# Softmax probability split moved ahead of the PE transpose, with high and low parts packed into two value matmuls over the full partition height

A Trainium2 kernel in raw Bass, reviewed for correctness before it was run.

## The reference

~~~python
import numpy as np
import jax
import jax.numpy as jnp
def _softmax(x, axis=-1):
    return jax.nn.softmax(x, axis=axis)
def _gelu(x):
    return jax.nn.gelu(x, approximate=True)
def _silu(x):
    return jax.nn.silu(x)
def _sigmoid(x):
    return jax.nn.sigmoid(x)
def _layernorm(x, axis=-1, eps=1e-05):
    m = jnp.mean(x, axis=axis, keepdims=True)
    v = jnp.var(x, axis=axis, keepdims=True)
    return (x - m) / jnp.sqrt(v + eps)
def _scatter_add(tgt, idx, src, axis=0):
    return tgt.at[idx].add(src)
def _segment_sum(src, seg, n):
    return jax.ops.segment_sum(src, seg, n)
kernel_name = 'mk_xattn_seq_d1_seqx_r2_b31990'
def setup_inputs(seed: int=0):
    np.random.seed(seed)
    _w = jnp.asarray
    def _rec_inputs():
        import jax
        import jax.numpy as jnp
        _rk = jax.random.key(seed)
        x = -0.0003929 + 0.9999 * jax.random.normal(jax.random.fold_in(_rk, 1), (4, 2048, 512), jnp.float32)
        _lenS = 2048 - jax.random.randint(jax.random.fold_in(_rk, 7), (4,), 0, max(1, 2048 // 4) + 1, jnp.int32)
        _lenS2 = 77 - jax.random.randint(jax.random.fold_in(_rk, 8), (4,), 0, max(1, 77 // 4) + 1, jnp.int32)
        _ctx_768P = jax.random.normal(jax.random.fold_in(_rk, 11), (4, 16, 384), jnp.float32)
        _ctx_768c = jax.random.dirichlet(jax.random.fold_in(_rk, 511), 0.3 * jnp.ones((16,), jnp.float32), (4, 77))
        _ctx_768t = jnp.einsum('bsk,bkd->bsd', _ctx_768c, _ctx_768P)
        _ctx_768t = _ctx_768t * jax.lax.rsqrt(jnp.mean(jnp.square(_ctx_768t)) + 1e-12) * 0.953939
        ctx_768 = -5.15168e-05 + 0.999825 * (_ctx_768t + 0.3 * jax.random.normal(jax.random.fold_in(_rk, 611), (4, 77, 384), jnp.float32))
        return (x, ctx_768)
    x, ctx_768 = _rec_inputs()
    def _L0_xattn_setup():
        import jax, jax.numpy as jnp
        import numpy as np
        D_TEXT, D_AUDIO, D_HID = (512, 384, 512)
        EPS = 1e-05
        def layer_norm(x, gamma, beta):
            mu = jnp.mean(x, axis=-1, keepdims=True)
            var = jnp.mean(jnp.square(x - mu), axis=-1, keepdims=True)
            return (x - mu) * jax.lax.rsqrt(var + EPS) * gamma + beta
        key = jax.random.key(seed)
        ks = jax.random.split(key, 8)
        B, L, S = (16, 512, 1024)
        def xavier(k, shape):
            bound = np.sqrt(6.0 / (shape[0] + shape[1]))
            return jax.random.uniform(k, shape, jnp.float32, -bound, bound)
        return {'H_l': jax.random.normal(ks[0], (B, L, D_TEXT), jnp.float32), 'H_a': jax.random.normal(ks[1], (B, S, D_AUDIO), jnp.float32), 'W_text': xavier(ks[2], (D_TEXT, D_HID)), 'b_text': jnp.zeros((D_HID,), jnp.float32), 'W_audio': xavier(ks[3], (D_AUDIO, D_HID)), 'b_audio': jnp.zeros((D_HID,), jnp.float32), 'W_out': xavier(ks[4], (D_HID, D_HID)), 'b_out': jnp.zeros((D_HID,), jnp.float32), 'g1': jnp.ones((D_HID,), jnp.float32), 'beta1': jnp.zeros((D_HID,), jnp.float32), 'g2': jnp.ones((D_HID,), jnp.float32), 'beta2': jnp.zeros((D_HID,), jnp.float32), 'g_out': jnp.ones((D_HID,), jnp.float32), 'beta_out': jnp.zeros((D_HID,), jnp.float32)}
    _L0_xattn_all = _L0_xattn_setup()
    _L0_xattn_in = {k: v for k, v in _L0_xattn_all.items() if k in ('W_text', 'b_text', 'W_audio', 'b_audio', 'W_out', 'b_out', 'g1', 'beta1', 'g2', 'beta2', 'g_out', 'beta_out')}
    del _L0_xattn_all
    return {'x': x, 'ctx_768': ctx_768, 'L0_xattn_W_text': _L0_xattn_in['W_text'], 'L0_xattn_b_text': _L0_xattn_in['b_text'], 'L0_xattn_W_audio': _L0_xattn_in['W_audio'], 'L0_xattn_b_audio': _L0_xattn_in['b_audio'], 'L0_xattn_W_out': _L0_xattn_in['W_out'], 'L0_xattn_b_out': _L0_xattn_in['b_out'], 'L0_xattn_g1': _L0_xattn_in['g1'], 'L0_xattn_beta1': _L0_xattn_in['beta1'], 'L0_xattn_g2': _L0_xattn_in['g2'], 'L0_xattn_beta2': _L0_xattn_in['beta2'], 'L0_xattn_g_out': _L0_xattn_in['g_out'], 'L0_xattn_beta_out': _L0_xattn_in['beta_out']}
def reference(x, ctx_768, L0_xattn_W_text, L0_xattn_b_text, L0_xattn_W_audio, L0_xattn_b_audio, L0_xattn_W_out, L0_xattn_b_out, L0_xattn_g1, L0_xattn_beta1, L0_xattn_g2, L0_xattn_beta2, L0_xattn_g_out, L0_xattn_beta_out):
    import jax
    import jax.numpy as jnp
    def _L0_xattn_ref(H_l, H_a, W_text, b_text, W_audio, b_audio, W_out, b_out, g1, beta1, g2, beta2, g_out, beta_out):
        import jax, jax.numpy as jnp
        import numpy as np
        D_TEXT, D_AUDIO, D_HID = (512, 384, 512)
        EPS = 1e-05
        def layer_norm(x, gamma, beta):
            mu = jnp.mean(x, axis=-1, keepdims=True)
            var = jnp.mean(jnp.square(x - mu), axis=-1, keepdims=True)
            return (x - mu) * jax.lax.rsqrt(var + EPS) * gamma + beta
        text_p = jnp.einsum('bld,dh->blh', H_l, W_text) + b_text
        audio_p = jnp.einsum('bsd,dh->bsh', H_a, W_audio) + b_audio
        Q = layer_norm(text_p, g1, beta1)
        K = layer_norm(audio_p, g2, beta2)
        V = audio_p
        scale = 1.0 / np.sqrt(D_HID).astype(np.float32)
        scores = jnp.einsum('blh,bsh->bls', Q, K) * scale
        alpha = jax.nn.softmax(scores, axis=-1)
        H_hyper = jnp.einsum('bls,bsh->blh', alpha, V)
        H_hyper = jnp.einsum('blh,hk->blk', H_hyper, W_out) + b_out
        return layer_norm(H_hyper + H_l, g_out, beta_out)
    x = _L0_xattn_ref(x, ctx_768, L0_xattn_W_text, L0_xattn_b_text, L0_xattn_W_audio, L0_xattn_b_audio, L0_xattn_W_out, L0_xattn_b_out, L0_xattn_g1, L0_xattn_beta1, L0_xattn_g2, L0_xattn_beta2, L0_xattn_g_out, L0_xattn_beta_out)
    return x
_drawn_inputs = setup_inputs
def setup_inputs(seed=0):
    import zlib
    import numpy as np
    out = dict(_drawn_inputs(seed))
    spreads = {'L0_xattn_b_text': (0.0, 0.431),
     'L0_xattn_b_audio': (0.0, 0.1),
     'L0_xattn_b_out': (0.0, 0.1),
     'L0_xattn_g1': (1.0, 0.2),
     'L0_xattn_beta1': (0.0, 0.413),
     'L0_xattn_g2': (1.0, 0.2),
     'L0_xattn_beta2': (0.0, 0.8),
     'L0_xattn_g_out': (1.0, 0.2),
     'L0_xattn_beta_out': (0.0, 0.1)}
    factors = {}
    for name, (base, spread) in spreads.items():
        noise = np.random.default_rng([zlib.crc32(name.encode()), seed]).standard_normal(out[name].shape)
        drawn = base * np.exp(spread * noise) if base else spread * noise
        out[name] = jnp.asarray(drawn.astype(out[name].dtype))
    for name, factor in factors.items():
        out[name] = (out[name] * factor).astype(out[name].dtype)
    return out
~~~

## The kernel before

This version passed the check below.

Parts that the change does not touch are left out, as marked.

~~~python
from contextlib import ExitStack
import concourse.bass as bass
from concourse import mybir
F32 = mybir.dt.float32
F32R = mybir.dt.float32r
ALU = mybir.AluOpType
ACT = mybir.ActivationFunctionType
AX_X = mybir.AxisListType.X
P = 128
EPS = 1e-5
def cross_attention(nc, x, ctx, w_text, b_text, w_audio, b_audio, w_out, b_out,
                    g1, beta1, g2, beta2, g_out, beta_out, out):
    B, L, D = x.shape
    _, S, DA = ctx.shape
    H = w_text.shape[1]
    KD, KA, KH = D // P, DA // P, H // P
    SCALE = float(H) ** -0.5
    assert D == H == 4 * P and DA % P == 0 and S < P
    T = 2
    ROWS = T * P
    STEPS = B * L // ROWS
    PER_BATCH = L // ROWS
    BS = B * S
    KEYS = [(at, min(P, BS - at)) for at in range(0, BS, P)]
    SW = S + 3
    SC = S + 1
    X_AT, X_ROW = 16, D + 32
    B_AT = 512 - P - SW
    QUAD_AT, QUAD_W = B_AT + SW - 1, D + 2
    LIN_B, SCORE_B, NX_B = SW - 1, 0, S
    LIN_A, SCORE_A, NX_A = 0, 1, S + 1
    WIDTH = [SW + D] + [D - k * P + SW for k in range(1, KD)]
    OFFSET = [sum(WIDTH[:k]) for k in range(KD)]
    Y_AT = [OFFSET[0] + SW] + OFFSET[1:]
    COLS = sum(WIDTH)
    FEAT_AT = [OFFSET[0]] + [OFFSET[k] + D - k * P for k in range(1, KD)]
    SCORE_AT = [FEAT_AT[0] + SCORE_B] + [FEAT_AT[k] + SCORE_A for k in range(1, KD)]
    LIN_AT = [FEAT_AT[0] + LIN_B] + [FEAT_AT[k] + LIN_A for k in range(1, KD)]
    NX_AT = [FEAT_AT[0] + NX_B] + [FEAT_AT[k] + NX_A for k in range(1, KD)]
    with ExitStack() as stack:
        def sb(name, shape, dt=F32):
            return stack.enter_context(nc.sbuf_tensor(name, shape, dt))
        def sem(name):
            return stack.enter_context(nc.semaphore(name))
        psT = stack.enter_context(nc.psum_tensor("psT", [P, 512], F32))
        psY = stack.enter_context(nc.psum_tensor("psY", [P, T, 1024], F32))
        psE = stack.enter_context(nc.psum_tensor("psE", [P, 512], F32))
        psO = stack.enter_context(nc.psum_tensor("psO", [P, 512], F32))
        psD = stack.enter_context(nc.psum_tensor("psD", [P, 512], F32))
        B_BANK = (psY[:, 0, 0:512], psY[:, 1, 0:512])
        A_BANK = (psY[:, 0, 512:1024], psY[:, 1, 512:1024])
        ident = sb("ident", [P, P])
        proj_hi = sb("proj_hi", [P, B, COLS], F32R)
        proj_lo = sb("proj_lo", [P, B, COLS], F32R)
        val_hi = sb("val_hi", [P, B, H], F32R)
        val_lo = sb("val_lo", [P, B, H], F32R)
        score_c = sb("score_c", [P, B, SC])
        score_d = psD[:, 0:BS].rearrange("p (b s) -> p b s", b=B)
        floor = psD[:, BS:BS + 2 * T]
        gain = sb("gain", [P, H])
        shift = sb("shift", [P, H])
        neg_half = sb("neg_half", [P, 4])
        xs_rows = sb("xs", [P, B, T, X_ROW])
        xs = xs_rows[:, :, :, X_AT:X_AT + D]
        x_hi = sb("x_hi", [P, 2, T, D], F32R)
        x_lo = sb("x_lo", [P, 2, T, D], F32R)
        sc = sb("sc", [P, B, T, SC])
        sc_part = sb("sc_part", [P, T, SC])
        stat = sb("stat", [P, B, 2 * T])
        stat_eps = sb("stat_eps", [P, B, 2 * T])
        rstd = sb("rstd", [P, B, 2 * T])
        logits = sb("logits", [P, 2, T, S])
        neg_max = sb("neg_max", [P, B, T])
        prob = sb("prob", [P, 2, T, S])
        prob_sum = sb("prob_sum", [P, B, T])
        inv_sum = sb("inv_sum", [P, B, T])
        prob_hi = sb("prob_hi", [S, 2, T * P], F32R)
        prob_lo = sb("prob_lo", [S, 2, T * P], F32R)
        hid = sb("hid", [P, 2, T, H])
        shift2 = sb("shift2", [P, B, T])
        zs = sb("zs", [P, B, T, H])
        waste_dve = sb("waste_dve", [P, 4, H + 32], mybir.dt.bfloat16)
        waste_act = sb("waste_act", [P, 2, H], mybir.dt.bfloat16)
        VECS = (g1, g2, beta2, b_audio, beta1, b_text)
        vec_rows = sb("vec_rows", [len(VECS) * KH, P])
        vec_cols = sb("vec_cols", [P, len(VECS) * KH])
        g1s = vec_cols[:, 0:KH]
        bt_rows = sb("bt_rows", [P, H])
# ... lines 89 to 116 left out
        kSqSum = borrow(0, BS)
        kT = borrow(1, KH * BS).rearrange("p (k n) -> p k n", k=KH)
        mean_of = borrow(1, P)
        mean_r = kg_hi[:, 0, 0:P]
        ones = borrow(1, P)
        diag = borrow(1, BS)
        assert len(KEYS) <= KA
        vb_hi = wa[:, 0:len(KEYS), :].bitcast(F32R)
        wt = xs_rows[:, 0:2, :, X_AT:X_AT + D].rearrange("p b t d -> p (b t) d")
        wo = xs_rows[:, 2:4, :, X_AT:X_AT + D].rearrange("p b t d -> p (b t) d")
        assert KH * D == B * H
        wtT_hi, wtT_lo = val_hi, val_lo
        wt_loaded = [sem(f"wt_loaded{k}") for k in range(KD)]
        wa_loaded = sem("wa_loaded")
        wo_loaded = [sem(f"wo_loaded{n}") for n in range(2)]
        ctx_loaded, vec_loaded = sem("ctx_loaded"), sem("vec_loaded")
        bt_loaded, bo_loaded = sem("bt_loaded"), sem("bo_loaded")
        gs_loaded, t_copied = sem("gs_loaded"), sem("t_copied")
        mean_r_ready = sem("mean_r_ready")
        ident_ready, ones_ready, gain_ready = sem("ident_ready"), sem("ones_ready"), sem("gain_ready")
        cxT_psum, cxT_ready = sem("cxT_psum"), sem("cxT_ready")
# ... lines 138 to 154 left out
        W_BANK = (psT[:], B_BANK[0], psD[:], psO[:])
        V_BANK = (A_BANK[0], A_BANK[1], B_BANK[1], psE[:])
        VAL_BANK = (psT[:], B_BANK[0], A_BANK[1])
        KSQ = (kSq0, A_BANK[1][:, 0:BS], B_BANK[1][:, 0:BS], psE[:, 0:BS])
        M_BANK = (B_BANK[0], A_BANK[0], psO[:], A_BANK[1])
        C_BANK, D_BANK = psE[:], psD[:]
# ... lines 161 to 163 left out
        projB_psum, proj_psum = sem("projB_psum"), sem("proj_psum")
        part_ready, sc_ready, quad_ready = sem("part_ready"), sem("sc_ready"), sem("quad_ready")
        stat_ready = sem("stat_ready")
        rstd_ready = sem("rstd_ready")
        logits_ready = sem("logits_ready")
        max_ready = sem("max_ready")
        prob_ready = sem("prob_ready")
        inv_ready, probT_psum = sem("inv_ready"), sem("probT_psum")
        prob_hi_ready, prob_lo_ready = sem("prob_hi_ready"), sem("prob_lo_ready")
        mix_psum, hid_ready, sq_ready = sem("mix_psum"), sem("hid_ready"), sem("sq_ready")
        shift2_ready = sem("shift2_ready")
        z_ready, zg_ready, out_ready = sem("z_ready"), sem("zg_ready"), sem("out_ready")
        LAST = STEPS - 1
        GAIN_P, SHIFT_P, MIX_P = psT[:], B_BANK[0], A_BANK[1]
        gain_p_ready, shift_p_ready, early_gain, gained_ready, out_tail = sem("gain_p_ready"), sem("shift_p_ready"), sem("early_gain"), sem("gained_ready"), sem("out_tail")
        SEGMENTS = sum(1 for at, w in KEYS for q in range(B) if max(q * S, at) < min((q + 1) * S, at + w))
        f32 = lambda ap: ap.bitcast(F32)
        def pipeline(eng, body, first):
            for b in range(1, B):
                body(b, 0, lambda lag, b=b: b - lag >= 0)
            for k in range(1, first):
                for b in range(B):
                    body(b, k, lambda lag, s=k * B + b: s - lag >= 0)
            with eng.Fori(first, STEPS // B) as i:
                for b in range(B):
                    body(b, i, lambda lag: True)
# ... lines 190 to 198 left out
        def _(sp):
            wt_rows = w_text.rearrange("(k p) h -> p k h", p=P)
            for k in range(2):
                sp.dma_start(wt[:, k, :], wt_rows[:, k, :]).then_inc(wt_loaded[k], 16)
            sp.dma_start(cx, ctx.rearrange("b s d -> s b d")).then_inc(ctx_loaded, 16)
            for k in range(2, KD):
                sp.dma_start(wt[:, k, :], wt_rows[:, k, :]).then_inc(wt_loaded[k], 16)
            sp.dma_start(wa[:], w_audio.rearrange("(k p) h -> p k h", p=P)).then_inc(wa_loaded, 16)
            wo_rows = w_out.rearrange("(k p) h -> p k h", p=P)
            sp.wait_ge(wt_loaded[2], 16)
            for n in range(2):
                sp.dma_start(wo[:, 2 * n:2 * n + 2, :], wo_rows[:, 2 * n:2 * n + 2, :]).then_inc(wo_loaded[n], 16)
            def copy_gram(k):
                at, n = Y_AT[k], D - k * P
                for buf, made in ((proj_hi, g_hi), (proj_lo, g_lo)):
                    sp.wait_ge(made, k + 1)
                    one = f32(buf[:, 0:1, at:at + n])
                    sp.dma_start(f32(buf[:, 1:B, at:at + n]), one.to_broadcast([P, B - 1, n])).then_inc(t_copied, 16)
            def body(b, i, live):
                if live(0):
                    if isinstance(i, int) and i == 0:
                        if b == 0:
                            sp.wait_ge(wtT_psum, KH)
                            sp.wait_ge(lin_ready, 2)
                        if b == 1:
                            copy_gram(0)
                            sp.wait_ge(lin_ready, KD)
                        if b == 2:
                            for k in range(1, KD):
                                copy_gram(k)
                            sp.wait_ge(wo_ready, KH)
                    for t in range(T):
                        wait_if_positive(sp, hid_ready, T, i, T * (b - B) + t + 1)
                        src = x[b, bass.ds(i * ROWS, ROWS), :].rearrange("(p t) d -> p t d", t=T)[:, t, :]
                        sp.dma_start(xs[:, b, t, :], src).then_inc(x_loaded[b][t], 16)
                if isinstance(i, int) and (i, b) == (0, B - 1):
                    sp.wait_ge(m_psum, KD)
                    for n, (at, w) in enumerate(KEYS):
                        for made, src, dst in ((val_hi_ready, f32(vb_hi), val_hi), (val_lo_ready, vbuf, val_lo)):
                            sp.wait_ge(made, n + 1)
                            for q in range(B):
                                lo, hi = max(q * S, at), min((q + 1) * S, at + w)
                                if lo < hi:
                                    sp.dma_start(f32(dst[lo - q * S:hi - q * S, q, :]), src[lo - at:hi - at, n, :]).then_inc(val_placed, 16)
                if live(6):
                    q, j = (b - 6) % B, i + (b - 6) // B
                    wait_if_positive(sp, out_ready, T, i, T * (b - 6) + T)
                    dst = out[q, bass.ds(j * ROWS, ROWS), :].rearrange("(p t) d -> p t d", t=T)
                    sp.dma_start(dst, zs[:, q, :, :]).then_inc(out_stored[q], 16)
            for b in range(B):
                body(b, 0, lambda lag, b=b: b - lag >= 0)
            for b in range(B):
                body(b, 1, lambda lag, b=b: B + b - lag >= 0)
            with sp.Fori(2, STEPS // B) as i:
                for b in range(B):
# ... lines 254 to 256 left out
            for q, t, done, count in ((LAST - 2, 0, out_ready, T * (LAST - 2) + 1), (LAST - 1, 0, out_tail, 1),
                                      (LAST - 1, 1, out_tail, 2), (LAST, 0, out_tail, 3),
                                      (LAST - 2, 1, out_ready, T * (LAST - 2) + 2), (LAST, 1, out_tail, 4)):
                sp.wait_ge(done, count)
                dst = out[q % B, bass.ds(q // B * ROWS, ROWS), :].rearrange("(p t) d -> p t d", t=T)[:, t, :]
                sp.dma_start(dst, zs[:, q % B, t, :]).then_inc(out_stored[q % B], 16)
            for b in range(B):
                sp.wait_ge(out_stored[b], 16 * (PER_BATCH + (1 if b >= B - 3 else 0)))
        @block.gpsimd
        def _(pool):
            nc.gpsimd.memset(ident[:], 1.0).then_inc(pool_own, 1)
            nc.gpsimd.memset(mean_of, 1.0 / H).then_inc(ones_ready, 1)
            nc.gpsimd.memset(ones, 1.0).then_inc(ones_ready, 1)
# ... lines 270 to 285 left out
            def keys_lo(k):
                pool.wait_ge(vT_ready, k + 1)
                pool.wait_ge(vT_hi_ready, k + 1)
                nc.gpsimd.tensor_tensor(vT_lo[:, k, :], vT[:, k, :], f32(vT_hi[:, k, :]), ALU.subtract).then_inc(vT_lo_ready, 1)
            def out_lo(k):
                pool.wait_ge(wo_hi_ready, k + 1)
                nc.gpsimd.tensor_tensor(wo_lo[:, k, :], wo[:, k, :], f32(wo_hi[:, k, :]), ALU.subtract).then_inc(wo_ready, 1)
            keys_lo(0)
            out_lo(0)
# ... lines 295 to 308 left out
            for k in range(KD):
                at = LIN_AT[k]
                nc.gpsimd.tensor_tensor(proj_lo[:, :, at], lin[:, k:k + 1].to_broadcast([P, B]),
                                        f32(proj_hi[:, :, at]), ALU.subtract).then_inc(lin_lo_ready, 1)
            pool.wait_ge(gs_loaded, 32)
            nc.gpsimd.tensor_scalar(gain[:], gain[:], float(H) ** 0.5, 0.0, ALU.mult, ALU.add).then_inc(gain_ready, 1)
            pool.wait_ge(gain_ready, 1)
            def gain_of(b, i, t, lag):
                q = (b - lag) % B
                wait_if_positive(pool, z_ready, T, i, T * (b - lag) + t + 1)
                nc.gpsimd.tensor_tensor(zs[:, q, t, :], zs[:, q, t, :], gain[:], ALU.mult).then_inc(zg_ready, 1)
            def shift_of(b, i, t, lag):
                q = (b - lag) % B
                wait_if_positive(pool, zg_ready, T, i, T * (b - lag) + t + 1)
                nc.gpsimd.tensor_tensor(zs[:, q, t, :], zs[:, q, t, :], shift[:], ALU.add).then_inc(out_ready, 1)
            def body(b, i, live):
# ... lines 325 to 364 left out
        def _(act):
            for n, v in enumerate(VECS):
                act.dma_start(vec_rows[n * KH:(n + 1) * KH, :], v.rearrange("(k p) -> k p", p=P)).then_inc(vec_loaded, 16)
            act.wait_ge(ones_ready, 1)
            nc.scalar.activation(waste_act[:, 0, 0:1], mean_of[:, 0:1], ACT.Exp).then_inc(act_own, 1)
            def load_row(row, v, loaded):
                act.dma_start(row[:], v.rearrange("(a h) -> a h", a=1).to_broadcast([P, H])).then_inc(loaded, 16)
            def text_sum(n, k):
                act.wait_ge(wt_loaded[k], 16)
# ... lines 374 to 376 left out
            def audio(k):
                act.wait_ge(vT_psum, k + 1)
                for dst, made in ((vT, vT_ready), (vT_hi, vT_hi_ready)):
                    nc.scalar.activation(dst[:, k, :], V_BANK[k][:, 0:BS], ACT.Identity,
                                         bias=vec_cols[:, 3 * KH + k:3 * KH + k + 1]).then_inc(made, 1)
            nc.scalar.activation(mean_r, mean_of, ACT.Copy).then_inc(mean_r_ready, 1)
            def out_hi(n):
                act.wait_ge(wo_loaded[n], 16)
                for k in (2 * n, 2 * n + 1):
                    nc.scalar.activation(wo_hi[:, k, :], wo[:, k, :], ACT.Copy).then_inc(wo_hi_ready, 1)
            text_sum(0, 1)
            text_sum(1, 3)
            load_row(bt_rows, b_text, bt_loaded)
            for k in range(KA):
                act.wait_ge(cxT_psum, k + 1)
                nc.scalar.activation(cxT[:, k, :], V_BANK[k][:, 0:BS], ACT.Copy).then_inc(cxT_ready, 1)
            for k in range(KH):
                act.wait_ge(wtT_psum, k + 1)
                nc.scalar.activation(wtT_hi[:, k, :], W_BANK[k], ACT.Copy).then_inc(wtT_hi_ready, 1)
            act.wait_ge(vec_ready, 1)
            audio(0)
# ... lines 398 to 418 left out
            def value_hi(n):
                w = KEYS[n][1]
                act.wait_ge(vmean_ready, n + 1)
                nc.scalar.activation(vb_hi[0:w, n, :], vbuf[0:w, n, :], ACT.Identity, bias=vmean[0:w, 1, n:n + 1]).then_inc(val_hi_ready, 1)
            for k in range(KH):
                act.wait_ge(kn_ready, k + 1)
                nc.scalar.activation(kT[:, k, :], kT[:, k, :], ACT.Identity,
                                     bias=vec_cols[:, 2 * KH + k:2 * KH + k + 1]).then_inc(kT_ready, 1)
                if k >= 1:
                    act.wait_ge(kT_ready, k)
                    nc.scalar.activation(kg_hi[:, k - 1, :], kT[:, k - 1, :], ACT.Copy, scale=g1s[:, k - 1:k]).then_inc(kg_hi_ready, 1)
            act.wait_ge(kT_ready, KH)
            nc.scalar.activation(kg_hi[:, KH - 1, :], kT[:, KH - 1, :], ACT.Copy, scale=g1s[:, KH - 1:KH]).then_inc(kg_hi_ready, 1)
            def hi_part(b, i, t):
                wait_if_positive(act, xT_psum, T, i, T * b + t + 1)
                wait_if_positive(act, proj_psum, T, i, T * (b - 2) + t + 1)
                nc.scalar.activation(x_hi[:, b % 2, t, :], psT[:], ACT.Copy).then_inc(x_hi_ready, 1)
            hi_part(0, 0, 0)
            act.wait_ge(cd_rows_psum, 1)
            nc.scalar.activation(cd_rows[:], C_BANK[0:2, 0:BS], ACT.Copy).then_inc(cd_rows_ready, 1)
            hi_part(0, 0, 1)
            for k in range(KD):
                act.wait_ge(m_psum, k + 1)
                nc.scalar.activation(proj_hi[:, :, SCORE_AT[k]:SCORE_AT[k] + S],
                                     M_BANK[k][:, 0:BS].rearrange("p (b s) -> p b s", b=B), ACT.Copy).then_inc(m_hi, 1)
                if k < len(KEYS):
                    value_hi(k)
# ... lines 446 to 454 left out
                wait_if_positive(act, shift2_ready, 1, i, b - 3)
                stored = i + (b - 4) // B
                if t == 0 and (not isinstance(stored, int) or stored > 0):
                    act.wait_ge(out_stored[q], 16 * stored)
                nc.scalar.activation(zs[:, q, t, :], hid[:, b % 2, t, :], ACT.Identity,
                                     bias=shift2[:, q, t:t + 1], scale=rstd[:, b, T + t:T + t + 1]).then_inc(z_ready, 1)
            def exponentials(b, i):
                q = (b - 2) % B
                wait_if_positive(act, max_ready, 1, i, b - 1)
                wait_if_positive(act, probT_psum, 1, i, b - 3)
                for t in range(T):
                    nc.scalar.activation(prob[:, b % 2, t, :], logits[:, b % 2, t, :], ACT.Exp,
                                         bias=neg_max[:, q, t:t + 1],
                                         accum_out=prob_sum[:, q, t:t + 1]).then_inc(prob_ready, 1)
            def prob_round(b, i):
                wait_if_positive(act, probT_psum, 1, i, b - 1)
                wait_if_positive(act, mix_psum, T, i, T * (b - 4) + T)
                nc.scalar.activation(prob_hi[:, b % 2, :], psE[0:S, 0:T * P], ACT.Copy).then_inc(prob_hi_ready, 1)
            def body(b, i, live):
                if live(0):
                    hi_part(b, i, 0)
                else:
                    params(GAIN_P, gain, x_lo_ready, T * STEPS, gain_p_ready)
                if live(3):
                    square(b, i, 0)
                if live(4):
                    normalise(b, i, 0)
                if live(2):
                    exponentials(b, i)
                if live(0):
                    hi_part(b, i, 1)
                if live(2):
                    prob_round(b, i)
                if live(3):
                    square(b, i, 1)
                if live(4):
                    normalise(b, i, 1)
            def params(where, row, freed, count, made):
                act.wait_ge(freed, count)
                nc.scalar.activation(where, row[:], ACT.Copy).then_inc(made, 1)
            pipeline(act, body, 1)
            END = STEPS // B
            params(SHIFT_P, shift, quad_ready, T * LAST + 1, shift_p_ready)
            normalise(1, END, 0)
            exponentials(1, END)
            prob_round(1, END)
            square(1, END, 0)
            square(1, END, 1)
            normalise(1, END, 1)
            for t in range(T):
                square(2, END, t)
        @block.vector
        def _(dve):
            own = [0]
            def link(ins):
                own[0] += 1
                ins.then_inc(dve_own, 1)
                dve.wait_ge(dve_own, own[0])
            def centre_text(n):
# ... lines 514 to 516 left out
                link(nc.vector.tensor_scalar(sums[:, k:k + 1], sums[:, 8 + k:9 + k], -1.0 / H, None, ALU.mult))
                nc.vector.tensor_scalar(wt[:, k, :], wt[:, k, :], sums[:, k:k + 1], None, ALU.add).then_inc(wc_ready, 1)
                dve.wait_ge(act_own, n + 2)
                nc.vector.tensor_scalar(wt[:, k + 1, :], wt[:, k + 1, :], sums[:, k + 1:k + 2], None, ALU.add).then_inc(wc_ready, 1)
            centre_text(0)
            centre_text(1)
            dve.wait_ge(vec_psum, 1)
            nc.vector.tensor_copy(vec_cols[:], psE[:, 0:len(VECS) * KH]).then_inc(vec_ready, 1)
            for k in range(KH):
                dve.wait_ge(wtT_hi_ready, k + 1)
                nc.vector.tensor_tensor(wtT_lo[:, k, :], W_BANK[k], f32(wtT_hi[:, k, :]), ALU.subtract).then_inc(wtT_lo_ready, 1)
            dve.wait_ge(bt_loaded, 16)
            link(nc.vector.reduce_sum(sums[:, 4:5], bt_rows[:], axis=AX_X))
            link(nc.vector.tensor_scalar(sums[:, 5:6], sums[:, 4:5], -1.0 / H, None, ALU.mult))
            nc.vector.tensor_scalar(bt_rows[:], bt_rows[:], sums[:, 5:6], None, ALU.add).then_inc(bc_ready, 1)
            dve.wait_ge(vec_ready, 1)
            nc.vector.scalar_tensor_tensor(cd_cols[:, :, 0], vec_cols[:, 5 * KH:6 * KH], sums[:, 5:6], g1s, ALU.add, ALU.mult).then_inc(cd_cols_ready, 1)
            nc.vector.tensor_scalar(cd_cols[:, :, 1], vec_cols[:, 4 * KH:5 * KH], SCALE, None, ALU.mult).then_inc(cd_cols_ready, 1)
            def linear(k):
                nc.vector.tensor_tensor_reduce(out=waste_dve[:, k, 0:H], in0=wt[:, k, :], in1=bt_rows[:], scale=2.0, scalar=0.0,
# ... lines 537 to 548 left out
            def lo_part(b, i, t):
                wait_if_positive(dve, x_hi_ready, T, i, T * b + t + 1)
                nc.vector.tensor_tensor(x_lo[:, b % 2, t, :], psT[:], f32(x_hi[:, b % 2, t, :]),
                                        ALU.subtract).then_inc(x_lo_ready, 1)
            dve.wait_ge(mean_psum, 1)
            for k in range(KH):
                nc.vector.tensor_tensor(kT[:, k, :], vT[:, k, :], A_BANK[0][:, 0:BS], ALU.subtract).then_inc(kc_ready, 1)
            t_lo(0)
            for k in range(1, KH):
                dve.wait_ge(ksq_ready, k + 1)
                if k > 1:
                    dve.wait_ge(ksqsum_ready, k - 1)
                nc.vector.tensor_tensor(kSqSum, kSq0 if k == 1 else kSqSum, KSQ[k], ALU.add).then_inc(ksqsum_ready, 1)
            link(nc.vector.memset(kvar[:], 1.0))
            t_lo(1)
# ... lines 564 to 570 left out
            for n in range(2):
                nc.vector.tensor_copy(pick[:, n, :], ident[0:2, n:n + 1].to_broadcast([2, P])).then_inc(pick_ready, 1)
            dve.wait_ge(lin_ready, KD)
            nc.vector.tensor_tensor_reduce(out=waste_dve[:, 0, 0:H], in0=bt_rows[:], in1=bt_rows[:], scale=1.0, scalar=0.0,
# ... lines 575 to 580 left out
            def value(n):
# ... lines 582 to 585 left out
                dve.wait_ge(val_ready, n + 1)
                nc.vector.tensor_scalar(vmean[0:w, 1, n:n + 1], vmean[0:w, 0, n:n + 1], -1.0 / H, None, ALU.mult).then_inc(vmean_ready, 1)
            def value_lo(n):
                w = KEYS[n][1]
                dve.wait_ge(val_hi_ready, n + 1)
                nc.vector.scalar_tensor_tensor(vbuf[0:w, n, :].bitcast(F32R), vbuf[0:w, n, :], vmean[0:w, 1, n:n + 1],
                                               f32(vb_hi[0:w, n, :]), ALU.add, ALU.subtract).then_inc(val_lo_ready, 1)
            dve.wait_ge(bo_loaded, 16)
            value(0)
# ... lines 595 to 599 left out
            for k in range(KH):
                dve.wait_ge(kg_hi_ready, k + 1)
                nc.vector.scalar_tensor_tensor(kg_lo[:, k, :], kT[:, k, :], g1s[:, k:k + 1], f32(kg_hi[:, k, :]),
                                               ALU.mult, ALU.subtract).then_inc(kg_lo_ready, 1)
            value(2)
            lo_part(0, 0, 0)
            lo_part(0, 0, 1)
            dve.wait_ge(dve_own, own[0])
            for k in range(KD):
                dve.wait_ge(m_hi, k + 1)
                dst = slice(SCORE_AT[k], SCORE_AT[k] + S)
                nc.vector.tensor_tensor(proj_lo[:, :, dst], M_BANK[k][:, 0:BS].rearrange("p (b s) -> p b s", b=B),
                                        f32(proj_hi[:, :, dst]), ALU.subtract).then_inc(m_lo, 1)
                if k == 0:
                    dve.wait_ge(cd_psum, 1)
                    nc.vector.tensor_copy(score_c[:, :, 0:S], C_BANK[:, 0:BS].rearrange("p (b s) -> p b s", b=B)).then_inc(cd_ready, 1)
                    dve.wait_ge(cd_psum, 2)
                    link(nc.vector.memset(floor, H * EPS))
# ... lines 618 to 634 left out
            def guard(b, i, live):
                if live(2):
                    wait_if_positive(dve, quad_ready, T, i, T * (b - 2) + T)
                wait_if_positive(dve, sq_ready, T, i, T * (b - 4) + T)
                nc.vector.scalar_tensor_tensor(stat_eps[:, b, :], stat[:, b, :], H * EPS, floor, ALU.add, ALU.max).then_inc(stat_ready, 1)
            def residual(b, i, t, mixed=None):
                q = (b - 3) % B
                wait_if_positive(dve, mix_psum, T, i, T * (b - 3) + t + 1)
# ... lines 643 to 646 left out
            def shifted_logits(b, i):
                q = (b - 2) % B
                wait_if_positive(dve, rstd_ready, 1, i, b - 1)
                wait_if_positive(dve, sc_ready, T, i, T * (b - 2) + T)
                wait_if_positive(dve, prob_ready, T, i, T * (b - 4) + T)
                for t in range(T):
                    nc.vector.scalar_tensor_tensor(logits[:, b % 2, t, :], sc[:, q, t, 0:S], rstd[:, b, t:t + 1],
                                                   score_d[:, q, :], ALU.mult, ALU.add).then_inc(logits_ready, 1)
                wait_if_positive(dve, logits_ready, T, i, T * (b - 2) + T)
                nc.vector.reduce_max(neg_max[:, q, :], logits[:, b % 2, :, :], axis=AX_X, negate=True).then_inc(max_ready, 1)
            def inverse_sum(b, i):
                q = (b - 2) % B
                wait_if_positive(dve, prob_ready, T, i, T * (b - 2) + T)
                nc.vector.reciprocal(inv_sum[:, q, :], prob_sum[:, q, :]).then_inc(inv_ready, 1)
            def prob_rest(b, i):
                wait_if_positive(dve, prob_hi_ready, 1, i, b - 1)
                nc.vector.tensor_tensor(prob_lo[:, b % 2, :], psE[0:S, 0:T * P], f32(prob_hi[:, b % 2, :]),
                                        ALU.subtract).then_inc(prob_lo_ready, 1)
            def body(b, i, live):
                if live(2) or live(4):
                    guard(b, i, live)
                if live(3):
                    residual(b, i, 0)
                if live(0):
                    lo_part(b, i, 0)
                if live(2):
                    shifted_logits(b, i)
                if live(1):
                    part_of_scores(b, i, 0)
                    scores_and_quad(b, i, 0)
                if live(3):
                    residual(b, i, 1)
                if live(0):
                    lo_part(b, i, 1)
                if live(2):
                    inverse_sum(b, i)
                    if not live(0):
                        dve.wait_ge(gain_p_ready, 1)
                        wait_if_positive(dve, z_ready, T, i, T * (b - 4) + 1)
                        nc.vector.tensor_tensor(zs[:, b, 0, :], zs[:, b, 0, :], GAIN_P, ALU.mult).then_inc(early_gain, 1)
                    prob_rest(b, i)
                if live(1):
                    part_of_scores(b, i, 1)
                    scores_and_quad(b, i, 1)
            def gained(j, t):
                q = j % B
                dve.wait_ge(hid_ready, T * j + t + 1)
                dve.wait_ge(out_stored[q], 16 * (PER_BATCH - 1))
                nc.vector.scalar_tensor_tensor(zs[:, q, t, :], hid[:, j % 2, t, :], sc[:, q, t, S:S + 1], GAIN_P,
                                               ALU.add, ALU.mult).then_inc(gained_ready, 1)
# ... lines 697 to 703 left out
            def late_guard(j, at, w, squares):
                dve.wait_ge(sq_ready, squares)
                nc.vector.scalar_tensor_tensor(stat_eps[:, j % B, at:at + w], stat[:, j % B, at:at + w], H * EPS, floor[:, 0:w],
                                               ALU.add, ALU.max).then_inc(stat_ready, 1)
            pipeline(dve, body, 2)
            END = STEPS // B
# ... lines 710 to 728 left out
        def _(pe):
# ... lines 730 to 761 left out
            audio_product(0)
            pe.wait_ge(vec_loaded, 16 * len(VECS))
            nc.tensor.transpose(psE[:, 0:len(VECS) * KH], vec_rows[:], ident[0:len(VECS) * KH, 0:len(VECS) * KH]).then_inc(vec_psum, 1)
            audio_product(1)
            audio_product(2)
# ... lines 767 to 836 left out
            pe.wait_ge(cd_rows_ready, 1)
            nc.tensor.matmul(C_BANK[:, 0:BS], pick[:, 0, :], cd_rows[:], start=True, stop=True).then_inc(cd_psum, 1)
            nc.tensor.matmul(D_BANK[:, 0:BS], pick[:, 1, :], cd_rows[:], start=True, stop=True).then_inc(cd_psum, 1)
            pe.wait_ge(val_ready, len(KEYS))
            for k in range(1, KD):
                score_weights(k)
            pe.wait_ge(lin_lo_ready, KD)
            PASSES = [(a, w, k) for k in (1, 0, 2, 3) for a, w in parts3(x_hi, x_lo, proj_hi, proj_lo)]
            def transpose_prob(b, i):
                wait_if_positive(pe, prob_ready, T, i, T * (b - 2) + T)
                wait_if_positive(pe, prob_lo_ready, 1, i, b - 2)
                for t in range(T):
                    last = nc.tensor.transpose(psE[0:S, t * P:(t + 1) * P], prob[:, b % 2, t, :], ident[:])
                last.then_inc(probT_psum, 1)
            def project(b, i, t, between=None):
                q, par = (b - 1) % B, (b - 1) % 2
                if isinstance(i, int) and (i, b, t) == (0, 2, 0):
                    pe.wait_ge(t_copied, 2 * 16 * KD)
                wait_if_positive(pe, x_lo_ready, T, i, T * (b - 1) + t + 1)
                wait_if_positive(pe, quad_ready, T, i, T * (b - 2) + t + 1)
                first = isinstance(i, int) and (i, b, t) == (0, 1, 0)
                if first:
                    pe.wait_ge(m_lo, 1)
                for n, (part, w) in enumerate(parts3(x_hi, x_lo, proj_hi, proj_lo)):
# ... lines 861 to 863 left out
                for n, (part, w, k) in enumerate(PASSES):
                    if first and n % 3 == 0:
                        pe.wait_ge(m_lo, k + 1)
                    if n == 3 and between is not None:
                        between(b, i)
                    at, n0 = (SW + P, D - P) if k == 0 else (OFFSET[k], WIDTH[k])
                    to = 512 + max(k - 1, 0) * P
                    last = nc.tensor.matmul(psY[:, t, to:to + n0], part[:, par, t, k * P:(k + 1) * P],
                                            w[:, q, at:at + n0], start=(n == 0), stop=(n == len(PASSES) - 1))
                last.then_inc(proj_psum, 1)
            def mix(b, i, t, lag, mixed=None):
                q = (b - lag) % B
                wait_if_positive(pe, prob_lo_ready, 1, i, b - lag + 1)
                if isinstance(i, int) and (i, b, t) == (0, 2, 0):
                    pe.wait_ge(val_placed, 2 * 16 * SEGMENTS)
                if mixed is None:
                    wait_if_positive(pe, hid_ready, T, i, T * (b - lag) + t)
                for n, (pr, v) in enumerate(((prob_hi, val_hi), (prob_hi, val_lo), (prob_lo, val_hi))):
                    last = nc.tensor.matmul(psO[:] if mixed is None else mixed, pr[:, (b - lag) % 2, t * P:(t + 1) * P], v[0:S, q, :],
                                            start=(n == 0), stop=(n == 2))
                last.then_inc(mix_psum, 1)
            def body(b, i, live):
                if live(0):
                    transpose_x(b, i, 0)
                if live(1):
                    project(b, i, 0)
                if live(3):
                    mix(b, i, 1, 3)
                if live(0):
# ... lines 893 to 898 left out
            END = STEPS // B
# ... lines 900 to 906 left out
_PRE = "L0_xattn_"
_INS = ["x", "ctx_768"] + [_PRE + n for n in ("W_text", "b_text", "W_audio", "b_audio", "W_out", "b_out",
                                              "g1", "beta1", "g2", "beta2", "g_out", "beta_out")]
def kernel(**inputs):
# ... lines 911 to 916 left out
    for name in _INS:
        a = _np.ascontiguousarray(inputs[name])
        arrays[f"in_{name}_dram"] = a
        args.append(nc.dram_tensor(f"in_{name}_dram", a.shape, _mybir.dt.from_np(a.dtype), kind="ExternalInput").ap())
    shape = inputs["x"].shape
    args.append(nc.dram_tensor("out_dram", shape, _mybir.dt.float32, kind="ExternalOutput").ap())
# ... lines 923 to 926 left out
~~~

## The change

The change cuts the value product from three matmuls per half-step to two by filling the contraction dimension. The 77 high parts and 77 low parts of the probabilities are laid side by side in `parts`, transposed as blocks of 128 and 103 rows, and multiplied by `val_a` and `val_b`, which hold matching stacks of high and low value rows. The probabilities themselves move into spare columns of `psD`. ScalarE and VectorE now split them before the transpose, and one ScalarE copy evacuates the whole transposed bank into `parts_t`.

~~~diff
--- before.py
+++ after.py
@@ -51,10 +51,10 @@
         A_BANK = (psY[:, 0, 512:1024], psY[:, 1, 512:1024])
         ident = sb("ident", [P, P])
         proj_hi = sb("proj_hi", [P, B, COLS], F32R)
         proj_lo = sb("proj_lo", [P, B, COLS], F32R)
-        val_hi = sb("val_hi", [P, B, H], F32R)
-        val_lo = sb("val_lo", [P, B, H], F32R)
+        val_a = sb("val_a", [P, B, H], F32R)
+        val_b = sb("val_b", [P, B, H], F32R)
         score_c = sb("score_c", [P, B, SC])
         score_d = psD[:, 0:BS].rearrange("p (b s) -> p b s", b=B)
         floor = psD[:, BS:BS + 2 * T]
         gain = sb("gain", [P, H])
@@ -70,13 +70,15 @@
         stat_eps = sb("stat_eps", [P, B, 2 * T])
         rstd = sb("rstd", [P, B, 2 * T])
         logits = sb("logits", [P, 2, T, S])
         neg_max = sb("neg_max", [P, B, T])
-        prob = sb("prob", [P, 2, T, S])
+        S_A = P - S
+        S_B = S - S_A
+        prob = psD[:, BS + 2 * T:BS + 2 * T + T * S].rearrange("p (t s) -> p t s", t=T)
+        parts = sb("parts", [P, T, 2 * S], F32R)
         prob_sum = sb("prob_sum", [P, B, T])
         inv_sum = sb("inv_sum", [P, B, T])
-        prob_hi = sb("prob_hi", [S, 2, T * P], F32R)
-        prob_lo = sb("prob_lo", [S, 2, T * P], F32R)
+        parts_t = sb("parts_t", [P, 2, T, 2, P], F32R)
         hid = sb("hid", [P, 2, T, H])
         shift2 = sb("shift2", [P, B, T])
         zs = sb("zs", [P, B, T, H])
         waste_dve = sb("waste_dve", [P, 4, H + 32], mybir.dt.bfloat16)
@@ -124,9 +126,9 @@
         vb_hi = wa[:, 0:len(KEYS), :].bitcast(F32R)
         wt = xs_rows[:, 0:2, :, X_AT:X_AT + D].rearrange("p b t d -> p (b t) d")
         wo = xs_rows[:, 2:4, :, X_AT:X_AT + D].rearrange("p b t d -> p (b t) d")
         assert KH * D == B * H
-        wtT_hi, wtT_lo = val_hi, val_lo
+        wtT_hi, wtT_lo = val_a, val_b
         wt_loaded = [sem(f"wt_loaded{k}") for k in range(KD)]
         wa_loaded = sem("wa_loaded")
         wo_loaded = [sem(f"wo_loaded{n}") for n in range(2)]
         ctx_loaded, vec_loaded = sem("ctx_loaded"), sem("vec_loaded")
@@ -169,15 +171,24 @@
         max_ready = sem("max_ready")
         prob_ready = sem("prob_ready")
         inv_ready, probT_psum = sem("inv_ready"), sem("probT_psum")
         prob_hi_ready, prob_lo_ready = sem("prob_hi_ready"), sem("prob_lo_ready")
+        parts_t_ready = sem("parts_t_ready")
         mix_psum, hid_ready, sq_ready = sem("mix_psum"), sem("hid_ready"), sem("sq_ready")
         shift2_ready = sem("shift2_ready")
         z_ready, zg_ready, out_ready = sem("z_ready"), sem("zg_ready"), sem("out_ready")
         LAST = STEPS - 1
         GAIN_P, SHIFT_P, MIX_P = psT[:], B_BANK[0], A_BANK[1]
         gain_p_ready, shift_p_ready, early_gain, gained_ready, out_tail = sem("gain_p_ready"), sem("shift_p_ready"), sem("early_gain"), sem("gained_ready"), sem("out_tail")
-        SEGMENTS = sum(1 for at, w in KEYS for q in range(B) if max(q * S, at) < min((q + 1) * S, at + w))
+        PLACES = ((True, val_a, 0, 0, S), (True, val_a, S, 0, S_A), (True, val_b, 0, S_A, S), (False, val_b, S_B, 0, S))
+        def segments(n):
+            at, w = KEYS[n]
+            for high, dst, row, first, last in PLACES:
+                for q in range(B):
+                    lo, hi = max(q * S + first, at), min(q * S + last, at + w)
+                    if lo < hi:
+                        yield high, dst, q, row + lo - q * S - first, lo - at, hi - lo
+        SEGMENTS = sum(1 for n in range(len(KEYS)) for _ in segments(n))
         f32 = lambda ap: ap.bitcast(F32)
         def pipeline(eng, body, first):
             for b in range(1, B):
                 body(b, 0, lambda lag, b=b: b - lag >= 0)
@@ -232,15 +243,14 @@
                         src = x[b, bass.ds(i * ROWS, ROWS), :].rearrange("(p t) d -> p t d", t=T)[:, t, :]
                         sp.dma_start(xs[:, b, t, :], src).then_inc(x_loaded[b][t], 16)
                 if isinstance(i, int) and (i, b) == (0, B - 1):
                     sp.wait_ge(m_psum, KD)
-                    for n, (at, w) in enumerate(KEYS):
-                        for made, src, dst in ((val_hi_ready, f32(vb_hi), val_hi), (val_lo_ready, vbuf, val_lo)):
-                            sp.wait_ge(made, n + 1)
-                            for q in range(B):
-                                lo, hi = max(q * S, at), min((q + 1) * S, at + w)
-                                if lo < hi:
-                                    sp.dma_start(f32(dst[lo - q * S:hi - q * S, q, :]), src[lo - at:hi - at, n, :]).then_inc(val_placed, 16)
+                    for n in range(len(KEYS)):
+                        sp.wait_ge(val_hi_ready, n + 1)
+                        sp.wait_ge(val_lo_ready, n + 1)
+                        for high, dst, q, row, at, w in segments(n):
+                            src = f32(vb_hi) if high else vbuf
+                            sp.dma_start(f32(dst[row:row + w, q, :]), src[at:at + w, n, :]).then_inc(val_placed, 16)
                 if live(6):
                     q, j = (b - 6) % B, i + (b - 6) // B
                     wait_if_positive(sp, out_ready, T, i, T * (b - 6) + T)
                     dst = out[q, bass.ds(j * ROWS, ROWS), :].rearrange("(p t) d -> p t d", t=T)
@@ -460,17 +470,21 @@
                                      bias=shift2[:, q, t:t + 1], scale=rstd[:, b, T + t:T + t + 1]).then_inc(z_ready, 1)
             def exponentials(b, i):
                 q = (b - 2) % B
                 wait_if_positive(act, max_ready, 1, i, b - 1)
-                wait_if_positive(act, probT_psum, 1, i, b - 3)
+                wait_if_positive(act, prob_lo_ready, 1, i, b - 2)
                 for t in range(T):
-                    nc.scalar.activation(prob[:, b % 2, t, :], logits[:, b % 2, t, :], ACT.Exp,
+                    nc.scalar.activation(prob[:, t, :], logits[:, b % 2, t, :], ACT.Exp,
                                          bias=neg_max[:, q, t:t + 1],
                                          accum_out=prob_sum[:, q, t:t + 1]).then_inc(prob_ready, 1)
             def prob_round(b, i):
+                wait_if_positive(act, prob_ready, T, i, T * (b - 2) + T)
+                wait_if_positive(act, probT_psum, 1, i, b - 2)
+                nc.scalar.activation(parts[:, :, S_B:S_B + S], prob, ACT.Copy).then_inc(prob_hi_ready, 1)
+            def parts_out(b, i):
                 wait_if_positive(act, probT_psum, 1, i, b - 1)
                 wait_if_positive(act, mix_psum, T, i, T * (b - 4) + T)
-                nc.scalar.activation(prob_hi[:, b % 2, :], psE[0:S, 0:T * P], ACT.Copy).then_inc(prob_hi_ready, 1)
+                nc.scalar.activation(parts_t[:, b % 2, :, :, :].rearrange("p t h r -> p (t h r)"), psE[:], ACT.Copy).then_inc(parts_t_ready, 1)
             def body(b, i, live):
                 if live(0):
                     hi_part(b, i, 0)
                 else:
@@ -480,12 +494,13 @@
                 if live(4):
                     normalise(b, i, 0)
                 if live(2):
                     exponentials(b, i)
+                    prob_round(b, i)
                 if live(0):
                     hi_part(b, i, 1)
                 if live(2):
-                    prob_round(b, i)
+                    parts_out(b, i)
                 if live(3):
                     square(b, i, 1)
                 if live(4):
                     normalise(b, i, 1)
@@ -497,8 +512,9 @@
             params(SHIFT_P, shift, quad_ready, T * LAST + 1, shift_p_ready)
             normalise(1, END, 0)
             exponentials(1, END)
             prob_round(1, END)
+            parts_out(1, END)
             square(1, END, 0)
             square(1, END, 1)
             normalise(1, END, 1)
             for t in range(T):
@@ -659,9 +675,10 @@
                 wait_if_positive(dve, prob_ready, T, i, T * (b - 2) + T)
                 nc.vector.reciprocal(inv_sum[:, q, :], prob_sum[:, q, :]).then_inc(inv_ready, 1)
             def prob_rest(b, i):
                 wait_if_positive(dve, prob_hi_ready, 1, i, b - 1)
-                nc.vector.tensor_tensor(prob_lo[:, b % 2, :], psE[0:S, 0:T * P], f32(prob_hi[:, b % 2, :]),
+                nc.vector.tensor_tensor(parts[:, :, S_B + S:2 * S], prob[:, :, 0:S_A], f32(parts[:, :, S_B:S_B + S_A]), ALU.subtract)
+                nc.vector.tensor_tensor(parts[:, :, 0:S_B], prob[:, :, S_A:S], f32(parts[:, :, S_B + S_A:S_B + S]),
                                         ALU.subtract).then_inc(prob_lo_ready, 1)
             def body(b, i, live):
                 if live(2) or live(4):
                     guard(b, i, live)
@@ -673,8 +690,10 @@
                     shifted_logits(b, i)
                 if live(1):
                     part_of_scores(b, i, 0)
                     scores_and_quad(b, i, 0)
+                if live(2):
+                    prob_rest(b, i)
                 if live(3):
                     residual(b, i, 1)
                 if live(0):
                     lo_part(b, i, 1)
@@ -683,9 +702,8 @@
                     if not live(0):
                         dve.wait_ge(gain_p_ready, 1)
                         wait_if_positive(dve, z_ready, T, i, T * (b - 4) + 1)
                         nc.vector.tensor_tensor(zs[:, b, 0, :], zs[:, b, 0, :], GAIN_P, ALU.mult).then_inc(early_gain, 1)
-                    prob_rest(b, i)
                 if live(1):
                     part_of_scores(b, i, 1)
                     scores_and_quad(b, i, 1)
             def gained(j, t):
@@ -842,12 +860,13 @@
                 score_weights(k)
             pe.wait_ge(lin_lo_ready, KD)
             PASSES = [(a, w, k) for k in (1, 0, 2, 3) for a, w in parts3(x_hi, x_lo, proj_hi, proj_lo)]
             def transpose_prob(b, i):
-                wait_if_positive(pe, prob_ready, T, i, T * (b - 2) + T)
-                wait_if_positive(pe, prob_lo_ready, 1, i, b - 2)
+                wait_if_positive(pe, prob_lo_ready, 1, i, b - 1)
+                wait_if_positive(pe, parts_t_ready, 1, i, b - 2)
                 for t in range(T):
-                    last = nc.tensor.transpose(psE[0:S, t * P:(t + 1) * P], prob[:, b % 2, t, :], ident[:])
+                    nc.tensor.transpose(psE[:, 2 * t * P:(2 * t + 1) * P], f32(parts[:, t, S_B:2 * S]), ident[:])
+                    last = nc.tensor.transpose(psE[0:S + S_B, (2 * t + 1) * P:(2 * t + 2) * P], f32(parts[:, t, 0:S + S_B]), ident[:])
                 last.then_inc(probT_psum, 1)
             def project(b, i, t, between=None):
                 q, par = (b - 1) % B, (b - 1) % 2
                 if isinstance(i, int) and (i, b, t) == (0, 2, 0):
@@ -872,16 +891,16 @@
                                             w[:, q, at:at + n0], start=(n == 0), stop=(n == len(PASSES) - 1))
                 last.then_inc(proj_psum, 1)
             def mix(b, i, t, lag, mixed=None):
                 q = (b - lag) % B
-                wait_if_positive(pe, prob_lo_ready, 1, i, b - lag + 1)
+                wait_if_positive(pe, parts_t_ready, 1, i, b - lag + 1)
                 if isinstance(i, int) and (i, b, t) == (0, 2, 0):
                     pe.wait_ge(val_placed, 2 * 16 * SEGMENTS)
                 if mixed is None:
                     wait_if_positive(pe, hid_ready, T, i, T * (b - lag) + t)
-                for n, (pr, v) in enumerate(((prob_hi, val_hi), (prob_hi, val_lo), (prob_lo, val_hi))):
-                    last = nc.tensor.matmul(psO[:] if mixed is None else mixed, pr[:, (b - lag) % 2, t * P:(t + 1) * P], v[0:S, q, :],
-                                            start=(n == 0), stop=(n == 2))
+                for n, (v, rows) in enumerate(((val_a, P), (val_b, S + S_B))):
+                    last = nc.tensor.matmul(psO[:] if mixed is None else mixed, parts_t[0:rows, (b - lag) % 2, t, n, :], v[0:rows, q, :],
+                                            start=(n == 0), stop=(n == 1))
                 last.then_inc(mix_psum, 1)
             def body(b, i, live):
                 if live(0):
                     transpose_x(b, i, 0)
~~~

## The check

The check is the build for the chip, then a run in the instruction-level simulator with its race detector on. The run must end, and the outputs must be finite and agree with the reference within bounds. The ways it can end:

A. it passes
B. a data race: two accesses to the same memory (SBUF, PSUM or DRAM) that nothing orders, a PSUM bank conflict among them
C. a semaphore race: a wait that different increments can meet, or an increment or clear that is not ordered with a wait and can change what the wait sees
D. deadlock or hang: instructions wait on each other for ever, whether the build finds the cycle, the simulator stops, or the run times out
E. NaN or inf turns up in an output or on the way
F. wrong values: finite, but they differ from the reference by more than the check allows
G. a read of memory that was never written or still holds another tile's data, or an access out of bounds
H. the build refuses the kernel: no space, an operand or instruction that the hardware rules do not allow, or a check of the builder such as low-precision accumulation
I. the chip stops the program with an error

## The review, before the run

**Layout.** S=77, so S_A=51 and S_B=26. `parts` holds low[51:77] at 0:26, high at 26:103 and low[0:51] at 103:154.
- The first transpose gives 77 high rows and 51 low rows. `val_a` pairs them with Vhi and Vhi[0:51].
- The second gives 26 low rows and 77 high rows, 103 in all. `val_b` pairs them with Vhi[51:77] and Vlo.
- The same three products are summed as before, and the row arithmetic in `segments` is correct.

**PSUM space.** `prob` takes psD columns 312:466, after `score_d` (0:308) and `floor` (308:312). The four transposes fill exactly 512 columns of psE.

**psD between ScalarE and VectorE.** Both engines use this bank, so order matters.
- `exponentials(b)` waits `max_ready`, which follows the `floor` and `score_d` reads of that step.
- `prob_rest(b)` waits `prob_hi_ready`, so the next `guard` comes after ScalarE has left the bank.
- The next `exponentials` waits `prob_lo_ready` for the previous step.
- The steady loop is ordered. The late guards in the tail are not shown.

**Reuse of buffers.**
- `parts`: `prob_round` waits `probT_psum` of the previous step.
- psE: `transpose_prob` waits `parts_t_ready` of the previous step.
- `parts_t`: two slots, and `parts_out` waits `mix_psum, T, i, T * (b - 4) + T`.
- These hold.

**First subtract in `prob_rest`.** It carries no increment. The second, on the same in-order engine, signals `prob_lo_ready`, so PE should see both. This leaves a small race risk.

**Rows 103:128 of psE.** `parts_out` copies `psE[:]`, but the odd blocks are written only on rows 0:103. Visible setup code writes psE columns 0:308, so columns 384:512 on those rows may never have been written. `mix` reads only `rows` = 103 of that block, so a NaN there would not reach the output. A strict read check might still object.

**`val_placed`, the least trusted place.** Before, `SEGMENTS` counted each (key block, batch) overlap once, giving 2+3+1 = 6. Each overlap had two DMAs, high and low. That made 12 DMAs and 192 increments, matching `2 * 16 * SEGMENTS`.

Now `SEGMENTS = sum(1 for n in range(len(KEYS)) for _ in segments(n))` counts every DMA of all four `PLACES`:
- val_a high, keys 0:77: 6 segments.
- val_a high, keys 0:51: 5 segments, since batch 3 (231:282) crosses key 256.
- val_b high, keys 51:77: 4 segments.
- val_b low, keys 0:77: 6 segments.

The total is 21. SP issues one `dma_start(...).then_inc(val_placed, 16)` per segment, in the single pass at `(i, b) == (0, B - 1)`. The semaphore therefore ends at 336.

The wait in `mix` still reads `pe.wait_ge(val_placed, 2 * 16 * SEGMENTS)`, which is now 672. No other increment of `val_placed` is visible, and the old count matched its 12 DMAs exactly.

PE reaches this wait at `(0, 2, 0)`, the first value product, and never leaves it. `mix_psum` stays at 0, so VectorE stops in `residual(3, 0, 0)`. `hid_ready` then never rises, and SP stops at its second round of x loads. All engines end up waiting. The factor of 2 should have gone when the count took in both parts.

**Other waits.** `prob_lo_ready` and `parts_t_ready` each rise once per step, and their thresholds match. Moving `prob_rest` earlier on VectorE adds no cycle: `prob_round` runs before `hi_part(b, i, 1)`, and the transpose needs only that step's split.

**Numerics.** The same float32r split is kept, with the low parts rounded before the transpose.

Chances: A 2%, B 4%, C 1%, D 86%, E 2%, F 1%, G 3%, H 1%, I 0%.

Forecast: D

## The result

The version read memory that it had not written, or went out of bounds.

~~~text
RuntimeError: Attempt to read data for psum tensor psE (id: 3) accessed memory that's partially uninitialized
~~~

## The repair

A later version passed the same check. Against the failing version:

~~~diff
--- before.py
+++ after.py
@@ -859,19 +859,19 @@
             for k in range(1, KD):
                 score_weights(k)
             pe.wait_ge(lin_lo_ready, KD)
             PASSES = [(a, w, k) for k in (1, 0, 2, 3) for a, w in parts3(x_hi, x_lo, proj_hi, proj_lo)]
             def transpose_prob(b, i):
                 wait_if_positive(pe, prob_lo_ready, 1, i, b - 1)
                 wait_if_positive(pe, parts_t_ready, 1, i, b - 2)
                 for t in range(T):
                     nc.tensor.transpose(psE[:, 2 * t * P:(2 * t + 1) * P], f32(parts[:, t, S_B:2 * S]), ident[:])
-                    last = nc.tensor.transpose(psE[0:S + S_B, (2 * t + 1) * P:(2 * t + 2) * P], f32(parts[:, t, 0:S + S_B]), ident[:])
+                    last = nc.tensor.transpose(psE[:, (2 * t + 1) * P:(2 * t + 2) * P], f32(parts[:, t, 0:P]), ident[:])
                 last.then_inc(probT_psum, 1)
             def project(b, i, t, between=None):
                 q, par = (b - 1) % B, (b - 1) % 2
                 if isinstance(i, int) and (i, b, t) == (0, 2, 0):
                     pe.wait_ge(t_copied, 2 * 16 * KD)
                 wait_if_positive(pe, x_lo_ready, T, i, T * (b - 1) + t + 1)
                 wait_if_positive(pe, quad_ready, T, i, T * (b - 2) + t + 1)
                 first = isinstance(i, int) and (i, b, t) == (0, 1, 0)
                 if first:
@@ -888,19 +888,19 @@
                     at, n0 = (SW + P, D - P) if k == 0 else (OFFSET[k], WIDTH[k])
                     to = 512 + max(k - 1, 0) * P
                     last = nc.tensor.matmul(psY[:, t, to:to + n0], part[:, par, t, k * P:(k + 1) * P],
                                             w[:, q, at:at + n0], start=(n == 0), stop=(n == len(PASSES) - 1))
                 last.then_inc(proj_psum, 1)
             def mix(b, i, t, lag, mixed=None):
                 q = (b - lag) % B
                 wait_if_positive(pe, parts_t_ready, 1, i, b - lag + 1)
                 if isinstance(i, int) and (i, b, t) == (0, 2, 0):
-                    pe.wait_ge(val_placed, 2 * 16 * SEGMENTS)
+                    pe.wait_ge(val_placed, 16 * SEGMENTS)
                 if mixed is None:
                     wait_if_positive(pe, hid_ready, T, i, T * (b - lag) + t)
                 for n, (v, rows) in enumerate(((val_a, P), (val_b, S + S_B))):
                     last = nc.tensor.matmul(psO[:] if mixed is None else mixed, parts_t[0:rows, (b - lag) % 2, t, n, :], v[0:rows, q, :],
                                             start=(n == 0), stop=(n == 1))
                 last.then_inc(mix_psum, 1)
             def body(b, i, live):
                 if live(0):
                     transpose_x(b, i, 0)
~~~

## Which parts matter

Each of these was run through the same check:

- only the part of the repair at lines 868 to 868 (from `last = nc.tensor.transpose(psE[0:S + S_B, (2 * t + 1) * P:(2 * t + 2) `) of the failing version: deadlocked ("DeadlockException: Deadlock detected! / simulate(): machine quiescent with 21 timeline(s) still parked — deadlock: /   core 0 I-1034: parked on SemWait { wait: SyncWait { sync_type: semaphore, id: 201, ant_name: Some("mix_psum"), wait_mode: sem_ge_imm, wait_value: Some(1), wait_reg: None }, receive_overhead_ns: 11 }")
- only the part of the repair at lines 897 to 897 (from `pe.wait_ge(val_placed, 2 * 16 * SEGMENTS)`) of the failing version: read memory that it had not written, or went out of bounds, as before

## Why

**The fault that stopped the run.** `parts_out` evacuates the whole bank: its source is `psE[:]`, 128 rows by 512 columns. The transposes do not fill it. Even blocks go to `psE[:, 2 * t * P:(2 * t + 1) * P]`, all 128 rows. Odd blocks go to `psE[0:S + S_B, (2 * t + 1) * P:(2 * t + 2) * P]`.

With S = 77, S_A = 51 and S_B = 26, `S + S_B` is 103. Rows 103:128 of columns 128:256 (t = 0) and 384:512 (t = 1) therefore get nothing from the transposes.

The printed setup code touches psE only in columns 0:308, for example through `C_BANK[:, 0:BS]` with BS = 308. So in the printed code nothing ever writes rows 103:128 of columns 384:512. ScalarE reads them in its first `parts_out`, at b = 2, i = 0. That fits the message, which names psE and "partially uninitialized" memory.

**A second fault behind it.** The new `SEGMENTS` counts every placement DMA of the four `PLACES`: 6 + 5 + 4 + 6 = 21. SP adds 16 per DMA, so `val_placed` ends at 336. The wait `pe.wait_ge(val_placed, 2 * 16 * SEGMENTS)` asks for 672. The factor 2 belonged to the old count, where each segment had a high and a low DMA.

**Why the read comes first.** In `mix`, `wait_if_positive(pe, parts_t_ready, 1, i, b - lag + 1)` stands before the `val_placed` wait. `parts_t_ready` is raised by `parts_out`. The first value product cannot get as far as the impossible wait until `parts_out` has completed, and the run ends in that copy.

**The repair.** The transpose line now takes `parts[:, t, 0:P]` and writes `psE[:, ...]`, all 128 rows. Columns 103:128 of `parts` hold the first 25 low parts, which `prob_rest` has written by then; `transpose_prob` waits for `prob_lo_ready`. Rows 103:128 of the odd blocks become finite copies. No value product uses them, because `mix` takes `parts_t[0:rows, ...]` with rows = 103 for that block. So this line makes a dead read defined and leaves the product unchanged.

Run alone, it removes the read error and exposes the deadlock. In code order, PE's `val_placed` wait stands before the matmuls and `last.then_inc(mix_psum, 1)`. The reported wait on `mix_psum` for value 1 matches VectorE's `residual(3, 0, 0)`, whose threshold is `T * (b - 3) + t + 1` = 1. VectorE waits for PE, and PE waits for increments that SP never issues. This is a short count, not a cycle that begins in the ordering.

The line `16 * SEGMENTS` sets that wait to 336. Run alone, it leaves the read error as before, so it has nothing to do with the reported message. The whole repair needs both lines.

**Not settled.** The message does not say which cells were unwritten. Columns 128:256 of the spare rows were probably filled by setup, though lines are left out. Nor is it shown which of the 21 parked waits is PE's; that PE holds at `val_placed` rests on the count and on the full repair passing. Narrowing the evacuation to the written rows instead should also remove the read error (not run).

## On a chip

The reported read looks harmless on a chip: the Trainium skill's PSUM page says PSUM simply keeps whatever earlier kernels left (0.0 in a fresh process), and by the code `mix` never takes rows 103:128 of the odd blocks. The count fault behind it would hang the chip, since by the code `val_placed` stops at 336 under a wait for 672, and the skill's page on debugging Trainium hangs lists unsatisfiable semaphore waits as a cause. Neither was run on a chip.

## The review in hindsight

The review found both faults and chose the letter of the later one. It located the unwritten rows exactly ("columns 384:512 on those rows may never have been written"), then set them aside with "a NaN there would not reach the output. A strict read check might still object." and gave G 3%. That low figure fits the idea that an unused read matters less; a check on reads acts at the copy, whether or not the value is used later.

The step that went wrong next was going straight to "PE reaches this wait at `(0, 2, 0)`" without asking what must happen before it. The first wait in `mix` is for `parts_t_ready`, which only `parts_out` raises. So the doubtful copy has to run before PE can reach `val_placed`, and that was readable from the code.

The deadlock analysis itself was right: 21 segments, 336 against 672, and VectorE stopping in `residual(3, 0, 0)` agree with the partial run, which parks on `mix_psum` for value 1.

## What to carry to other kernels

When a copy evacuates a whole PSUM bank, compare its rows and columns with the union of what was written there; the simulator refuses a read of unwritten cells even when no later instruction uses them. When two faults are found, follow the waits to see which instruction must run first, because a fault that stops the run there hides the later one. When a helper that counts DMAs changes what it counts, recompute every threshold built from it: here a leftover factor of 2 turned 336 into 672 and deadlocked.
